# A change to a kernel

A Trainium2 kernel in raw Bass. Each change is traced through the code before it is run; then its result is given, and at the end why.

## The inputs

From the reference program:

~~~python
kernel_name = 'mk_pixart_seq_d1_seqx_r2_222b25'
~~~

The reference program's inputs, by name, type and shape:

~~~text
x: float32 [16, 256, 512]
cond_1024: float32 [16, 512]
ctx_1024: float32 [16, 256, 512]
L0_xcond_ln1_w: float32 [1024, 512]
L0_xcond_ln1_b: float32 [1024]
L0_xcond_ln2_w: float32 [1024, 512]
L0_xcond_ln2_b: float32 [1024]
L0_xcond_ln3_w: float32 [1024, 512]
L0_xcond_ln3_b: float32 [1024]
L0_xcond_qkv_w: float32 [1536, 512]
L0_xcond_sa_out_w: float32 [512, 512]
L0_xcond_q_w: float32 [512, 512]
L0_xcond_k_w: float32 [512, 512]
L0_xcond_v_w: float32 [512, 512]
L0_xcond_ca_out_w: float32 [512, 512]
L0_xcond_ffn_w1: float32 [2048, 512]
L0_xcond_ffn_b1: float32 [2048]
L0_xcond_ffn_w2: float32 [512, 2048]
L0_xcond_ffn_b2: float32 [512]
~~~

## The kernel

This version passes the check below. Parts that the changes do not touch are left out, as marked.

~~~python
from contextlib import ExitStack
import concourse.bass as bass
import numpy as np
from concourse import mybir
F32 = mybir.dt.float32
F32R = mybir.dt.float32r
ACT = mybir.ActivationFunctionType
ALU = mybir.AluOpType
AX = mybir.AxisListType
P = 128
EPS = 1e-5
ROPE_BASE = 10000.0
# ... lines 13 to 19 stand in the diff
BY_ACT = 2
NE = 3
def stage_order(B):
    N = 2 * B
    places = {}
    def put(place, *step):
        places.setdefault(place, []).append(step)
    def weight_rows(place, rows, gap, lead):
        for n, row in enumerate(rows):
            put(place + gap * n - lead, "w_load", *row)
            put(place + gap * n, "w_high", *row)
            put(place + gap * n + LOW, "w_low", *row)
    def layer_rows(layer, m):
        return [(layer, m, c) for c in range(KC)]
    def spread(first, count, units):
        last = {}
        for n, unit in enumerate(units):
            place = first + n * count // len(units)
            put(place, *unit)
            last[unit[:4]] = place
        return last
    def project(m, i, t):
        return [("project", m, i, t, c) for c in range(KC)]
    def turns(last):
        for step, place in last.items():
            put(place + 5, "rope_high", *step[1:])
            put(place + 7, "rope_low", *step[1:])
            put(place + 7, "spill", *step[1:])
    def shares(*stretches):
        last = {}
        for first, count, units in stretches:
            last.update(spread(first, count, units))
        return last
    for i in range(-1, N):
# ... lines 54 to 60 left out
        if ahead < N + 2:
# ... lines 62 to 66 left out
            for half in range(2):
                put(x_place + 3 * half, "turn_x", ahead, half)
                put(x_place + 2 + 3 * half, "x_high", ahead, half)
                put(x_place + 4 + 3 * half, "x_low", ahead, half)
        if ahead < N:
            if ahead >= B:
                put(p - 10, "ctx_load", ahead)
# ... lines 74 to 80 stand in the diff
                turns(shares((p + 46, 12, q[:4]), (p + 74, 10, q[4:])))
                shares((p + 96, 12, v[:4]), (p + 110, 14, v[4:]))
            else:
                turns(spread(p + 18, 11, k))
# ... lines 85 to 101 stand in the diff
                    put(p + begins[c], "early", c, j)
        if i == B - 2:
            weight_rows(p + 6, layer_rows(1, "k"), 3, 8)
# ... lines 105 to 125 stand in the diff
    for c, row in enumerate(rows["o"]):
# ... lines 127 to 133 stand in the diff
            yield ("x_load", 0)
    for row in rows["k"]:
        yield ("w_load", *row)
    for row in rows["q"]:
# ... lines 138 to 143 left out
    def split(m, cs, after=None):
# ... lines 145 to 150 left out
        for kind in ("rope_high", "rope_low", "spill"):
# ... lines 152 to 158 left out
    for half in range(2):
        yield ("turn_x", 0, half)
    for half in range(2):
# ... lines 162 to 168 left out
    early = [step for place in sorted(places) if place < -24 for step in places.pop(place)]
    turns_of_x = ("turn_x", "x_high", "x_low")
    yield from project("k", 0, 0)
    yield from (step for step in early if step[0] in ("stats", "norm"))
    yield from project("q", 0, 0)
    yield from (step for step in early if step[0] == "scale")
# ... lines 175 to 185 stand in the diff
    for place in sorted(place for place in places if place < 0):
        yield from places.pop(place)
    for t in range(T):
        yield from project("v", 0, t)
    HEADS = 16 * N
    for n in range(HEADS + LAG + 6):
# ... lines 192 to 203 left out
    yield ("store", N - 1)
def block_kernel(nc, x, condT, ctxT, lnT, lnb, attnT, w1T, b1, w2T, b2, cos, sin, pick, ident_in, x1, x2, out):
    B, L, D = x.shape
    H = 2 * pick.shape[1]
    HD = D // H
    HALF = HD // 2
    F = b1.shape[1] * P
    HG = H // 2
# ... lines 212 to 218 stand in the diff
    nth = {}
    for step in order:
        kinds[step[0]] = kinds.get(step[0], 0) + 1
        nth[step] = kinds[step[0]]
    products, raw_turn = {}, {}
    for step in order:
        if step[0] == "project" and step[4] == KC - 1:
            products[step[1:4]] = len(products) + 1
# ... lines 227 to 231 left out
    for m, i, t in products:
# ... lines 233 to 235 left out
            sums[i, t] = len(sums) + 1
    NW = 4
    slot_loads, turn = [0] * NW, 0
    for step in order:
        if step[0] == "w_load":
            slot = turn % NW
            turn += 1
        elif step[0] == "mod_load" and step[1]:
            slot = step[3]
        else:
            continue
        slot_loads[slot] += 1
        raw_turn[step] = (slot, slot_loads[slot])
    raw_before, held = {}, {}
    for step in order:
        if step in raw_turn:
            slot = raw_turn[step][0]
# ... lines 253 to 255 left out
    for step in order:
# ... lines 257 to 261 left out
    NB = 3
    score_users = [step for step in order if step[0] in ("scores", "weigh", "max_turn", "mix")]
    score_turn = {step: n for n, step in enumerate(score_users)}
    NS = 5
    with ExitStack() as whole:
        turned = {m: nc.dram_tensor(f"{m}_turned", (2, D, 2, L), F32, kind="Internal").ap() for m in "qk"}
        def sem(name):
            return whole.enter_context(nc.semaphore(name))
        def keep(name, shape, dt=F32):
            return whole.enter_context(nc.sbuf_tensor(name, shape, dt))
        ident = keep("ident", [P, P])
# ... lines 273 to 289 left out
        w_split = sem("w_split")
        with ExitStack() as stage:
            def sb(name, shape, dt=F32):
                return stage.enter_context(nc.sbuf_tensor(name, shape, dt))
            w_raw = sb("w_raw", [P, NW, D])
# ... lines 295 to 301 stand in the diff
            mv = sb("mv", [P, T, 2])
            rstd_in = sb("rstd_in", [P, T])
            rstd = sb("rstd", [P, T])
            xT = sb("xT", [P, KC, L])
            (x_hi, ctx_hi), (x_lo, ctx_lo) = ([both[:, n, :, :] for n in range(2)] for both in (xx_hi, xx_lo))
            rope_c = [sb(f"rope_c{n}", [P, 2, L]) for n in range(2)]
# ... lines 308 to 324 stand in the diff
            def psum(name, n):
                return stage.enter_context(nc.psum_tensor(name, [P, n, 512], F32))
            ps_s = psum("ps_s", NS)
            ps_g = psum("ps_g", NB)
            prob_row = prob.rearrange("p n t l -> p (n t l)")
            first_mods = [[prob_row[:, (KC * h + c) * D:(KC * h + c + 1) * D] for c in range(KC)] for h in range(2)]
            first_in = [[sem(f"first_mod_in{h}{part}") for part in range(2)] for h in range(2)]
# ... lines 332 to 342 stand in the diff
                                 "max_turned", "weigh_done", "mix_done", "rows_used"))
            mod_copied = sem("mod_copied")
            w_hi_done, x_full, x_hi_done, ctx_hi_done, rot_hi_done, v_done, maxes_copied, exp_done, total_done, log_done, o_hi_done = (
                sem(n) for n in ("w_hi_done", "x_full", "x_hi_done", "ctx_hi_done", "rot_hi_done", "v_done",
                                 "maxes_copied", "exp_done", "total_done", "log_done", "o_hi_done"))
# ... lines 348 to 360 stand in the diff
                return w[:, row, :].rearrange("p (s h d) -> p h s d", s=2, d=HALF)
            def bank(step):
                return bank_turn[step] % NB
# ... lines 364 to 382 left out
            def score_bank(step):
                return score_turn[step] % NS
# ... lines 385 to 400 left out
            def raw_row(layer, m, c):
                if (layer, m) == (0, "q"):
                    return first_q[c], first_q_in[c], 16
                slot, loads = raw_turn["w_load", layer, m, c]
# ... lines 405 to 424 left out
            def attention_tensor(eng):
                for step in order:
# ... lines 427 to 437 left out
                    elif kind == "mod":
# ... lines 439 to 442 left out
                        for c in range(KC):
                            if n:
                                slot, loads = raw_turn["mod_load", n, h, c]
# ... lines 446 to 450 left out
                            ins = eng.matmul(ps_g[c * 2 * B:(c + 1) * 2 * B, bank(step), :], cond_sb[:, c * B:(c + 2) * B], row,
                                             start=True, stop=True)
                        ins.then_inc(mod_done, 1)
                    elif kind == "mod_turn":
# ... lines 455 to 458 left out
                        for k in range(KC):
                            ins = eng.transpose(ps_g[:, bank(step), k * P:(k + 1) * P], mod_parts[n][:, k * P:(k + 1) * P], ident[:, :])
                        ins.then_inc(mod_turned, 1)
                    elif kind == "turn_x":
                        i, half = step[1:]
                        eng.wait_ge(x_normed, T * (i + 1))
                        for c in range(2):
                            for t in range(T):
                                k = 2 * half + c
                                ins = eng.transpose(ps_g[:, bank(step), c * L + t * P:c * L + (t + 1) * P],
                                                    xn[:, t, k * P:(k + 1) * P], ident[:, :])
                        ins.then_inc(x_turned, 1)
                    elif kind == "early":
                        row, j = 2 * step[1], step[2]
                        eng.wait_ge(w_split, nth["w_low", "ffn", row, 0])
                        for k in range(KC):
                            if k % 2 == 0:
                                eng.wait_ge(x_low_done, nth["x_low", N_ITEMS + j, k // 2])
                            for n, (w, xx) in enumerate(((w_hi, xx_hi), (w_lo, xx_hi), (w_hi, xx_lo))):
                                ins = eng.matmul(ps_g[:, bank(step), 0:L], w[:, row, k * P:(k + 1) * P], xx[:, j, k, :],
                                                 start=k == 0 and n == 0, stop=k == KC - 1 and n == 2)
                        ins.then_inc(early_done, 1)
                    elif kind == "project":
# ... lines 482 to 486 left out
                        eng.wait_ge(w_split, nth["w_low", layer, m, c])
                        hi, lo = sides(m, i)
                        for j, (a, w) in enumerate(((hi, w_hi), (hi, w_lo), (lo, w_hi))):
                            if m in "vo":
                                ins = eng.matmul(ps_g[:, b, :], a[:, c, t * P:(t + 1) * P], w[:, row, :],
                                                 start=c == 0 and j == 0, stop=c == KC - 1 and j == 2)
                                continue
                            for s in range(2):
                                ins = eng.matmul(ps_g[:, b, s * L:(s + 1) * L], w[:, row, (T * s + t) * P:(T * s + t + 1) * P], a[:, c, :],
                                                 start=c == 0 and j == 0 and s == 0, stop=c == KC - 1 and j == 2, skip_group_check=True)
# ... lines 497 to 538 stand in the diff
                                    n = OH * (KC * i + c) + j
                                    ins = eng.matmul(ps_s[j * HD:(j + 1) * HD, b, cols],
                                                     v_sb[i % NV][:, k, c * P + j * HD:c * P + (j + 1) * HD],
                                                     prob[:, n % NP, k, :], start=k == 0, stop=k == T - 1)
# ... lines 543 to 550 stand in the diff
                    kind = step[0]
                    if kind == "w_high":
                        layer, m, c = step[1:]
                        raw, loaded, value = raw_row(layer, m, c)
                        row = m if layer == "ffn" else MATS.index(m) * KC + c
                        eng.wait_ge(loaded, value)
                        if layer == 1:
                            used = nth["project", m, B - 1, 1, c] - products[m, B - 1, 1]
                            if c == KC - 1:
                                eng.wait_ge(product_done, products[m, B - 1, 1])
# ... lines 561 to 574 left out
                    elif kind == "turn_x":
# ... lines 576 to 584 left out
                        for c in range(2):
                            k = 2 * half + c
                            ins = eng.activation(xT[:, k, :], ps_g[:, bank(step), c * L:(c + 1) * L], ACT.Identity,
                                                 bias=gb[:, layer, KC + k, b:b + 1], scale=gb[:, layer, k, b:b + 1])
                        ins.then_inc(x_full, 1)
                    elif kind == "x_high":
                        i, half = step[1:]
                        eng.wait_ge(x_full, nth[step])
                        if i >= 2 and half == 0:
                            eng.wait_ge(product_done, x_users(i))
                        ks = slice(2 * half, 2 * half + 2)
                        eng.activation(sides("q", i)[0][:, ks, :], xT[:, ks, :], ACT.Copy).then_inc(x_hi_done, 1)
                    elif kind == "ctx_split":
                        i = step[1]
                        eng.wait_ge(ctx_in, 16 * (i - B + 1))
                        before, readers = (i - 1, "kv") if i > B else (i - 2, "qkv")
                        eng.wait_ge(product_done, max(products[m, before, t] for m in readers for t in range(T)))
# ... lines 602 to 614 stand in the diff
                        if n > NT:
# ... lines 616 to 645 stand in the diff
                        if n >= NP:
                            eng.wait_ge(mix_done, (n - NP) // OH + 1)
                        eng.activation(prob[:, n % NP, :, :].rearrange("p t l -> p (t l)"), ps_s[:, score_bank(step), :],
                                       ACT.Exp).then_inc(exp_done, 1)
                    elif kind == "o_split":
                        G = step[1]
                        i, g = divmod(G, 2)
                        eng.wait_ge(mix_done, 2 * (G + 1))
                        if i and g == 0:
                            eng.wait_ge(product_done, products["o", i - 1, 1])
                        eng.activation(o_hi[:, 2 * g:2 * g + 2, :], ps_s[:, score_bank(("mix", G)), :].rearrange("p (c l) -> p c l", l=L),
                                       ACT.Copy).then_inc(o_hi_done, 1)
                eng.preload_act_table_set("gelu_and_others")
            def attention_vector(eng):
# ... lines 660 to 662 left out
                for step in order:
# ... lines 664 to 686 left out
                    elif kind == "mod_add":
# ... lines 688 to 691 left out
                        mine = gb[:, n, h * KC:(h + 1) * KC, :]
                        of_chunk = ps_g[:, bank(("mod_turn", n, h)), :].rearrange("p (k c b) -> p k b c", c=KC, b=2 * B)
                        before = ln_b[:, n, h * KC:(h + 1) * KC].unsqueeze(2).broadcast_to([P, KC, B])
                        eng.tensor_reduce(mine, of_chunk[:, :, 0:B, :], AX.X, ALU.add).then_inc(mod_summed, 1)
                        eng.wait_ge(mod_summed, nth[step])
                        if h == 0:
                            eng.scalar_tensor_tensor(mine, mine, 1.0, before, ALU.add, ALU.add).then_inc(mod_added, 1)
                        else:
                            eng.tensor_tensor(mine, mine, before, ALU.add).then_inc(mod_added, 1)
                    elif kind == "w_low":
                        layer, m, c = step[1:]
                        raw = raw_row(layer, m, c)[0]
                        row = m if layer == "ffn" else MATS.index(m) * KC + c
# ... lines 705 to 716 stand in the diff
                        b = bank(("project", m, i, t, 0))
                        if n == 1:
                            eng.wait_ge(small_in["cos"], 16)
                            eng.wait_ge(small_in["sin"], 16)
                        eng.wait_ge(product_done, products[m, i, t])
                        if n > 2:
                            eng.wait_ge(rot_lo_done, n - 2)
                        pair = ps_g[:, b, :].rearrange("p (s l) -> p s l", s=2)
                        eng.tensor_tensor(rope_c[n % 2][:, :, :], pair, cos_sb[:, :].unsqueeze(1).broadcast_to([P, 2, L]),
                                          ALU.mult).then_inc(cos_done, 1)
                        if n > 1:
# ... lines 728 to 733 stand in the diff
                        if t == 0:
                            eng.wait_ge(res_in, 16 * (i + 1))
                        eng.tensor_tensor(res[:, t, :], ps_g[:, bank(("project", "o", i, t, 0)), :], res[:, t, :],
                                          ALU.add).then_inc(res_added, 1)
                    elif kind == "early":
                        c, j = step[1:]
                        eng.wait_ge(early_done, nth[step])
                        eng.tensor_copy(early_hidden(c)[:, j * L:(j + 1) * L], ps_g[:, bank(step), 0:L]).then_inc(early_kept, 1)
                    elif kind == "scores":
                        n = step[1]
# ... lines 744 to 765 stand in the diff
                        eng.wait_ge(o_hi_done, G + 1)
                        chunks = slice(2 * (G % 2), 2 * (G % 2) + 2)
                        eng.tensor_tensor(o_lo[:, chunks, :], ps_s[:, score_bank(("mix", G)), :].rearrange("p (c l) -> p c l", l=L),
                                          o_hi[:, chunks, :].bitcast(F32), ALU.subtract).then_inc(o_lo_done, 1)
                    elif kind == "turn_x" and step[1] >= BY_ACT:
                        i, half = step[1:]
                        layer, b = divmod(i, B)
                        if half == 0:
                            eng.wait_ge(mod_added, nth["mod_add", layer, 1])
                            if i < B or i >= N_ITEMS:
                                eng.wait_ge(x_low_done, nth["x_low", i - 1, 1])
                            else:
                                eng.wait_ge(ctx_low_done, 2 * (i - B + 1))
                        eng.wait_ge(x_turned, nth[step])
                        for c in range(2):
                            k = 2 * half + c
# ... lines 782 to 792 stand in the diff
                    kind = step[0]
                    if kind == "norm":
                        i = step[1]
                        eng.wait_ge(norm_var, i + 1)
                        if i:
                            eng.wait_ge(x_normed, T * i)
                        eng.tensor_tensor(rstd[:, :], rstd_in[:, :], neg_half[:, 0:T], ALU.pow).then_inc(rstd_done, 1)
                    elif kind == "x_low":
# ... lines 801 to 804 left out
                        eng.tensor_tensor(lo[:, ks, :], xT[:, ks, :], hi[:, ks, :].bitcast(F32), ALU.subtract).then_inc(x_low_done, 1)
# ... lines 806 to 825 left out
            def attention_sync(eng):
# ... lines 827 to 834 left out
                for step in order:
# ... lines 836 to 840 left out
                    elif kind == "mod_load":
# ... lines 842 to 848 left out
                        slot = raw_turn[step][0]
# ... lines 850 to 855 left out
                    elif kind == "w_load":
                        layer, m, c = step[1:]
                        slot = raw_turn[step][0]
                        if left := raw_left(step):
                            eng.wait_ge(*left)
                        if layer == "ffn":
                            eng.dma_start(hidden_view(m, w_raw[:, slot, :]), hidden_row(m)).then_inc(raw_in[slot], 16)
                        else:
                            eng.dma_start(w_raw[:, slot, :],
                                          attnT[layer, MATS.index(m), c * P:(c + 1) * P, :]).then_inc(raw_in[slot], 16)
                    elif kind == "ctx_load":
                        i = step[1]
                        eng.wait_ge(x_low_done, nth["x_low", i - 1, 1])
                        eng.dma_start(xT[:, :, :], ctxT[i - B].rearrange("(c p) l -> p c l", p=P)).then_inc(ctx_in, 16)
                    elif kind == "spill":
# ... lines 871 to 877 stand in the diff
                        eng.wait_ge(rot_lo_done, n)
                        eng.dma_start(out_to[1], rot_lo[:, n % NT, :, :].bitcast(F32)).then_inc(spilled[m][t], 16)
# ... lines 880 to 902 stand in the diff
                        if i:
                            eng.wait_ge(x_out, 16 * i)
                        eng.dma_start(res[:, :, :], (x1 if layer else x)[b].rearrange("(t p) d -> p t d", p=P)).then_inc(res_in, 16)
                    elif kind == "store":
                        i = step[1]
                        layer, b = divmod(i, B)
# ... lines 909 to 916 left out
        with ExitStack() as stage:
            def sb(name, shape, dt=F32):
                return stage.enter_context(nc.sbuf_tensor(name, shape, dt))
# ... lines 920 to 922 left out
            PER = U // L
            PAIRS = FC // 2
            W_PLACE = {1: 0, 2: 1, 4: 2, 5: 3, 6: 4, 7: 5, 3: 6}
            X_PLACE = {n: n - 1 for n in range(1, 8)}
# ... lines 927 to 929 left out
            X_ORDER = (1, 2, 3, 7, 5, 6, 4)
# ... lines 931 to 934 left out
            NR = 4
# ... lines 936 to 955 left out
            ps_y = stage.enter_context(nc.psum_tensor("ps_y", [P, UT, 512], F32))
            ps_h = stage.enter_context(nc.psum_tensor("ps_h", [P, 4, 512], F32))
# ... lines 958 to 1038 left out
            def bank(p, n):
                return BANK[n] if n in BANK else 3 * (p % 2)
# ... lines 1041 to 1054 left out
            def turned(u, j, half):
                return 2 * (PER * (u - 1) + j) + half + 1
            def hidden_tensor(eng):
                ahead = pairs_begun = 0
                for step in hidden:
                    if step[0] == "turn":
# ... lines 1061 to 1068 left out
                        for c in range(2):
                            for t in range(T):
                                k = 2 * half + c
                                ins = eng.transpose(ps_h[:, 2, c * L + t * P:c * L + (t + 1) * P], xn[:, t, k * P:(k + 1) * P], ident[:, :])
                        ins.then_inc(fx_turned, 1)
                    elif step[0] == "up":
# ... lines 1075 to 1082 left out
                        for j, (w, xx, k) in enumerate(products_of):
                            ins = eng.matmul(ps_h[:, c % 2, :].rearrange("p (j l) -> p j l", l=L), w[:, k * P:(k + 1) * P], xx[:, :, k, :],
# ... lines 1085 to 1429 left out
def kernel(x, cond_1024, ctx_1024, L0_xcond_ln1_w, L0_xcond_ln1_b, L0_xcond_ln2_w, L0_xcond_ln2_b,
# ... lines 1431 to 1435 left out
    B, L, D = a["x"].shape
    half = 16
    cos, sin = rope_tables(L, half)
# ... lines 1439 to 1456 left out
        "pick": np.tile(np.eye(D // (2 * half) // 2, dtype=np.float32), (2, 1)),
# ... lines 1458 to 1461 left out
    ins = [nc.dram_tensor(f"in_{n}", v.shape, mybir.dt.from_np(v.dtype), kind="ExternalInput").ap() for n, v in arrays.items()]
# ... lines 1463 to 1467 left out
~~~

## The check

Each version is built for the chip and then run in the instruction-level simulator with its race detector on. The run must end, and the outputs must be finite and agree with the reference within bounds. A version can fail by a data race, a semaphore race, a deadlock, NaN or inf, wrong values, a read of memory that it has not written, or a refusal by the build. The simulator fills memory that was never written with NaN and refuses most reads of bytes that still belong to an earlier tile.

## Change 1, to the kernel above

~~~diff
--- before.py
+++ after.py
@@ -13,7 +13,7 @@
 MATS = "qkvo"
 KC = 4
 T = 2
-LAG = 8
+LAG = 13
 WARM_START, WARM_X = 14, 14
 LOW = 5
 EARLY = 8
@@ -74,7 +74,7 @@
                 put(p + 6, "ctx_split", ahead)
             k, q, v = (project(m, ahead, 0) + project(m, ahead, 1) for m in "kqv")
             if ahead < B:
-                turns(shares((p + 29, 6, k[:4]), (p + 46, 7, k[4:])))
+                turns(spread(p + 29, 13, k))
                 spread(p + 66, 11, v)
             elif ahead == N - 1:
                 turns(shares((p + 29, 7, k[:4]), (p + 60, 12, k[4:])))
@@ -85,17 +85,17 @@
                 if ahead == B:
                     spread(p + 46, 7, v)
                 else:
-                    shares((p + 29, 6, v[:4]), (p + 46, 7, v[4:]))
+                    spread(p + 29, 13, v)
             if ahead < N - 1:
-                turns(spread(p + 53, 13, q))
+                turns(spread(p + 42, 13, q))
         if i >= 1:
-            put(p + (14 if i == N - 1 else 20), "res_load", i - 1)
-            spread(p + 37, 9, [("project", "o", i - 1, t, c) for cs in (range(KC - 1), (KC - 1,)) for t in range(T) for c in cs])
-            put(p + 48, "store", i - 1)
+            put(p + 32, "res_load", i - 1)
+            spread(p + 55, 9, [("project", "o", i - 1, t, c) for cs in (range(KC - 1), (KC - 1,)) for t in range(T) for c in cs])
+            put(p + 66, "store", i - 1)
         if i == N - 1:
-            put(p + 52, "res_load", i)
+            put(p + 68, "res_load", i)
             for c in range(KC - 1):
-                spread(p + (58, 66, 83)[c], 6, [("project", "o", i, t, c) for t in range(T)])
+                spread(p + (73, 81, 98)[c], 6, [("project", "o", i, t, c) for t in range(T)])
         if i == N - 1:
             for j, begins in enumerate(((28, 31, 34), (49, 56, 86))):
                 for c in range(NE):
@@ -105,21 +105,17 @@
             weight_rows(p + 19, layer_rows(1, "q"), 3, 8)
             weight_rows(p + 31, layer_rows(1, "v"), 3, 8)
         if i == B:
-            weight_rows(p + 48, layer_rows(1, "o"), 3, 8)
+            weight_rows(p + 66, layer_rows(1, "o"), 3, 8)
         if i == N - 2:
             weight_rows(p + 45, [("ffn", k, 0) for k in (0, 2, 4, 1, 3, 5, 6, 7)], 5, 15)
     for G in range(2 * N):
-        for half in range(2):
-            put(24 * G + 12 * half + 12, "log", G, half)
-            put(24 * G + 12 * half + 13, "max_split", G, half)
-            put(24 * G + 12 * half + 19, "max_turn", G, half)
-            put(24 * G + 12 * half + 20, "max_copy", G, half)
-            put(24 * G + 12 * half + 23, "max_spread", G, half)
-        if G:
-            put(24 * G - 20, "stack", "k", G)
-            put(24 * G - 17, "stack", "q", G)
+        for n, kind in ((24, "log"), (25, "max_split"), (30, "max_turn"), (31, "max_copy"), (32, "max_rows")):
+            put(24 * G + n, kind, G)
+    for quad in range(2, 4 * N):
+        put(12 * quad - 20, "stack", "k", quad)
+        put(12 * quad - 17, "stack", "q", quad)
     for G in range(2 * N):
-        place = 3 * (8 * G + LAG + 9) + 2
+        place = 3 * (8 * G + LAG + 8) + 2
         for n, kind in enumerate(("mix", "o_split", "o_low")):
             put(place + n, kind, G)
     rows = {m: layer_rows(0, m) for m in MATS}
@@ -127,7 +123,7 @@
         put(4 * c + 4, "w_high", *row)
         put(4 * c + 4 + LOW, "w_low", *row)
     yield ("warm", WARM_START)
-    yield ("pick",)
+    yield ("ones",)
     for h in range(2):
         yield ("mod_load", 0, h, None)
         if h == 0:
@@ -175,11 +171,13 @@
     yield from rotated("k", 0)
     yield from project("k", 0, 1)
     yield from rotated("q", 0)
-    yield ("stack", "k", 0)
+    for quad in range(2):
+        yield ("stack", "k", quad)
     yield from (step for step in early if step[0] in turns_of_x)
     yield from project("q", 0, 1)
     yield from rotated("k", 1)
-    yield ("stack", "q", 0)
+    for quad in range(2):
+        yield ("stack", "q", quad)
     yield from split("v", range(KC), "o")
     yield from rotated("q", 1)
     yield ("b1_load",)
@@ -212,7 +210,7 @@
     FC = F // P
     ROWS = 3 * HD
     OH = 4
-    MROWS = ROWS + 2 * OH
+    MROWS = ROWS + 2
     N_ITEMS = 2 * B
     order = list(stage_order(B))
     kinds = {}
@@ -295,7 +293,6 @@
             ln_b = sb("ln_b", [P, 3, 2 * KC])
             cond_sb = sb("cond_sb", [P, (KC + 1) * B])
             cos_sb = sb("cos_sb", [P, L])
-            pick_sb = sb("pick_sb", [P, OH])
             sin_sb = sb("sin_sb", [P, L])
             xn = sb("xn", [P, T, D])
             stats = sb("stats", [P, T, 6])
@@ -308,17 +305,18 @@
             rope_s = sb("rope_s", [P, 2, L])
             NT = 2
             rot_hi, rot_lo = (sb(f"rot_{part}", [P, NT, 2, L], F32R) for part in ("hi", "lo"))
-            NG = 3
-            qT = sb("qT", [MROWS, NG, HG, L], F32R)
-            kT = sb("kT", [MROWS, NG, HG, L], F32R)
+            NQ = 6
+            qT = sb("qT", [MROWS, NQ, OH, L], F32R)
+            kT = sb("kT", [MROWS, NQ, OH, L], F32R)
             NV = 3
             v_sb = [sb(f"v_sb{n}", [P, T, D]) if n == (N_ITEMS - 1) % NV else v_kept[(N_ITEMS - 2 - n) % NV == 0] for n in range(NV)]
             neg_max = [sb(f"neg_max{n}", [P, T, HG]) for n in range(2)]
             total = [sb(f"total{n}", [P, T, HG]) for n in range(2)]
-            log_sb = [sb(f"log_sb{n}", [P, T, OH]) for n in range(2)]
-            shift = sb("shift", [P, T, OH])
-            max_parts = sb("max_parts", [P, T, MROWS])
-            NP = 10
+            log_sb = sb("log_sb", [P, T, HG])
+            shift = sb("shift", [P, T, HG])
+            max_parts = sb("max_parts", [P, T, ROWS])
+            max_rows = [sb(f"max_rows{n}", [2 * HG, L], F32R) for n in range(2)]
+            NP = 9
             prob = sb("prob", [P, NP, T, L])
             o_hi = sb("o_hi", [P, KC, L], F32R)
             o_lo = sb("o_lo", [P, KC, L], F32R)
@@ -332,11 +330,12 @@
             first_q = [v_sb[1 + c // 2][:, c % 2, :] for c in range(KC)]
             first_q_in = [sem(f"first_q_in{c}") for c in range(KC)]
             mod_parts = [prob_row[:, 2 * KC * D:(2 * KC + 1) * D], w_raw[:, 0, :], w_raw[:, 0, :]]
-            small_in = {name: sem(f"{name}_in") for name in ("cond", "lnb", "ident", "pick", "cos", "sin")}
+            small_in = {name: sem(f"{name}_in") for name in ("cond", "lnb", "ident", "cos", "sin")}
             x_in, res_in, ctx_in = (sem(n) for n in ("x_in", "res_in", "ctx_in"))
             raw_in = [sem(f"raw_in{n}") for n in range(NW)]
             spilled = {m: [sem(f"spilled_{m}{t}") for t in range(T)] for m in "qk"}
-            stack_in = {m: [sem(f"stack_{m}{n}") for n in range(2)] for m in "qk"}
+            stack_in = {m: [sem(f"stack_{m}{n}") for n in range(4)] for m in "qk"}
+            max_rows_in = [sem(f"max_rows_in{n}") for n in range(2)]
             STACKS = {"q": 2, "k": 3}
             mod_done, mod_turned, x_turned, product_done, scores_done, max_turned, weigh_done, mix_done, rows_used = (
                 sem(n) for n in ("mod_done", "mod_turned", "x_turned", "product_done", "scores_done",
@@ -348,13 +347,13 @@
             parts_cleared = sem("parts_cleared")
             cond_padded = sem("cond_padded")
             early_done, early_kept = sem("early_done"), sem("early_kept")
-            constants_set, picked, mod_summed, mod_added, norm_stats, norm_means, norm_var, x_normed, x_low_done, ctx_low_done = (
-                sem(n) for n in ("constants_set", "picked", "mod_summed", "mod_added", "norm_stats", "norm_means", "norm_var",
+            constants_set, ones_set, mod_summed, mod_added, norm_stats, norm_means, norm_var, x_normed, x_low_done, ctx_low_done = (
+                sem(n) for n in ("constants_set", "ones_set", "mod_summed", "mod_added", "norm_stats", "norm_means", "norm_var",
                                  "x_normed", "x_low_done", "ctx_low_done"))
             cos_done, rope_taken, max_done, shift_done, max_hi_done, max_split, o_lo_done, res_added = (
                 sem(n) for n in ("cos_done", "rope_taken", "max_done", "shift_done", "max_hi_done",
                                  "max_split", "o_lo_done", "res_added"))
-            rstd_done, rope_added, rot_lo_done, maxes_spread = (sem(n) for n in ("rstd_done", "rope_added", "rot_lo_done", "maxes_spread"))
+            rstd_done, rope_added, rot_lo_done = (sem(n) for n in ("rstd_done", "rope_added", "rot_lo_done"))
             def by_halves(w, row, m):
                 if m not in ("q", "k"):
                     return w[:, row, :]
@@ -497,42 +496,41 @@
                         ins.then_inc(product_done if c == KC - 1 else rows_used, 1)
                     elif kind == "scores":
                         n = step[1]
-                        G, j = divmod(n, HG)
+                        quad, j = divmod(n, OH)
                         if j == 0:
                             for m in "kq":
-                                eng.wait_ge(stack_in[m][G % 2], 16 * STACKS[m] * (G // 2 + 1))
+                                eng.wait_ge(stack_in[m][quad % 4], 16 * STACKS[m] * (quad // 4 + 1))
                         for t in range(T):
-                            ins = eng.matmul(ps_s[:, score_bank(step), t * L:(t + 1) * L], qT[0:ROWS, G % NG, j, t * P:(t + 1) * P],
-                                             kT[0:ROWS, G % NG, j, :], start=True, stop=True)
+                            ins = eng.matmul(ps_s[:, score_bank(step), t * L:(t + 1) * L], qT[0:ROWS, quad % NQ, j, t * P:(t + 1) * P],
+                                             kT[0:ROWS, quad % NQ, j, :], start=True, stop=True)
                         ins.then_inc(scores_done, 1)
                     elif kind == "max_turn":
-                        G, half = step[1:]
-                        eng.wait_ge(max_split, nth[step])
-                        if G == 0:
-                            eng.wait_ge(parts_cleared, 1)
+                        G = step[1]
+                        eng.wait_ge(max_split, G + 1)
                         for t in range(T):
-                            ins = eng.transpose(ps_s[0:MROWS, score_bank(step), t * P:(t + 1) * P],
-                                                max_parts[:, t, :], ident[:, :])
+                            ins = eng.transpose(ps_s[0:2 * HG, score_bank(step), t * P:(t + 1) * P],
+                                                max_parts[:, t, 0:2 * HG], ident[:, :])
                         ins.then_inc(max_turned, 1)
                     elif kind == "weigh":
                         n = step[1]
-                        G, j = divmod(n, HG)
-                        if j % OH < 2:
-                            eng.wait_ge(maxes_spread if j % OH else maxes_copied, nth["max_turn", G, j // OH])
+                        quad, j = divmod(n, OH)
+                        if n % HG == 0:
+                            G = n // HG
+                            eng.wait_ge(max_rows_in[G % 2], 16 * 2 * (G // 2 + 1))
                         if n == 0:
-                            eng.wait_ge(picked, 2 * NG)
+                            eng.wait_ge(ones_set, 1)
                         for t in range(T):
-                            ins = eng.matmul(ps_s[:, score_bank(step), t * L:(t + 1) * L], kT[:, G % NG, j, t * P:(t + 1) * P],
-                                             qT[:, G % NG, j, :], start=True, stop=True)
+                            ins = eng.matmul(ps_s[:, score_bank(step), t * L:(t + 1) * L], kT[:, quad % NQ, j, t * P:(t + 1) * P],
+                                             qT[:, quad % NQ, j, :], start=True, stop=True)
                         ins.then_inc(weigh_done, 1)
                     elif kind == "mix":
                         G = step[1]
                         i, g = divmod(G, 2)
                         b = score_bank(step)
-                        eng.wait_ge(exp_done, HG * (G + 1))
                         if g == 0:
                             eng.wait_ge(v_done, values[i, 1])
                         for c in (2 * g, 2 * g + 1):
+                            eng.wait_ge(exp_done, OH * (KC * i + c + 1))
                             cols = slice((c % 2) * L, (c % 2 + 1) * L)
                             for k in range(T):
                                 for j in range(OH):
@@ -543,8 +541,6 @@
                             ins.then_inc(mix_done, 1)
             def attention_scalar(eng):
                 eng.preload_act_table_set("natural_log_exp_and_others")
-                for s in range(2):
-                    eng.dma_start(pick_sb[ROWS + s * OH:ROWS + (s + 1) * OH, :], pick[0:OH, 0:OH]).then_inc(small_in["pick"], 16)
                 eng.dma_start(ident[:, :], ident_in).then_inc(small_in["ident"], 16)
                 eng.dma_start(ln_b[:, :, :], lnb).then_inc(small_in["lnb"], 16)
                 for step in order:
@@ -602,13 +598,6 @@
                         for half in range(2):
                             ks = slice(2 * half, 2 * half + 2)
                             eng.activation(ctx_hi[:, ks, :], xT[:, ks, :], ACT.Copy).then_inc(ctx_hi_done, 1)
-                    elif kind == "project" and step[1] == "v" and step[4] == KC - 1:
-                        i, t = step[2:4]
-                        eng.wait_ge(product_done, products["v", i, t])
-                        if i >= NV and t == 0:
-                            eng.wait_ge(mix_done, KC * (i - NV + 1))
-                        eng.activation(v_sb[i % NV][:, t, :], ps_g[:, bank(("project", "v", i, t, 0)), :],
-                                       ACT.Copy).then_inc(v_done, 1)
                     elif kind == "rope_high":
                         n = ropes[step[1:]]
                         eng.wait_ge(rope_added, n)
@@ -616,30 +605,39 @@
                             eng.wait_ge(*rot_free(n))
                         eng.activation(rot_hi[:, n % NT, :, :], rope_c[n % 2][:, :, :], ACT.Copy).then_inc(rot_hi_done, 1)
                     elif kind == "max_copy":
-                        G, half = step[1:]
-                        step = ("max_turn", G, half)
-                        eng.wait_ge(max_turned, nth[step])
-                        if G >= NG:
-                            eng.wait_ge(weigh_done, HG * (G - NG) + OH * (half + 1))
-                        eng.activation(qT[ROWS:MROWS, G % NG, OH * half, :], ps_s[ROWS:MROWS, score_bank(step), 0:L],
+                        G = step[1]
+                        eng.wait_ge(max_turned, G + 1)
+                        if G >= 2:
+                            eng.wait_ge(max_rows_in[G % 2], 16 * 2 * (G // 2))
+                        eng.activation(max_rows[G % 2][:, :], ps_s[0:2 * HG, score_bank(("max_turn", G)), 0:L],
                                        ACT.Copy).then_inc(maxes_copied, 1)
+                    elif kind == "max_rows":
+                        G = step[1]
+                        eng.wait_ge(maxes_copied, G + 1)
+                        if G >= NQ // 2:
+                            eng.wait_ge(weigh_done, HG * (G - NQ // 2 + 1))
+                        first = 2 * G % NQ
+                        for s in range(2):
+                            into = qT[ROWS + s:ROWS + s + 1, first:first + 2, :, :]
+                            eng.dma_start(into.rearrange("p g h l -> p (g h) l").bitcast(F32),
+                                          max_rows[G % 2][s * HG:(s + 1) * HG, :].bitcast(F32)).then_inc(max_rows_in[G % 2], 16)
                     elif kind == "total":
                         n = step[1]
                         G, j = divmod(n, HG)
                         eng.wait_ge(max_done, n + 1)
                         if j == 0 and G >= 2:
-                            eng.wait_ge(log_done, 2 * (G - 1))
+                            eng.wait_ge(log_done, G - 1)
                         scores = ps_s[:, score_bank(("scores", n)), :]
                         for t in range(T):
                             ins = eng.activation(scores[:, t * L:(t + 1) * L], scores[:, t * L:(t + 1) * L], ACT.Exp,
                                                  bias=neg_max[G % 2][:, t, j:j + 1], accum_out=total[G % 2][:, t, j:j + 1])
                         ins.then_inc(total_done, 1)
                     elif kind == "log":
-                        G, half = step[1:]
-                        eng.wait_ge(total_done, HG * G + OH * (half + 1))
-                        if nth[step] > 2:
-                            eng.wait_ge(shift_done, nth[step] - 2)
-                        eng.activation(log_sb[half][:, :, :], total[G % 2][:, :, OH * half:OH * (half + 1)], ACT.Ln).then_inc(log_done, 1)
+                        G = step[1]
+                        eng.wait_ge(total_done, HG * (G + 1))
+                        if G:
+                            eng.wait_ge(shift_done, G)
+                        eng.activation(log_sb[:, :, :], total[G % 2][:, :, :], ACT.Ln).then_inc(log_done, 1)
                     elif kind == "weigh":
                         n = step[1]
                         eng.wait_ge(weigh_done, n + 1)
@@ -705,12 +703,8 @@
                         eng.wait_ge(w_hi_done, nth[step])
                         eng.tensor_tensor(by_halves(w_lo, row, m), raw, by_halves(w_hi, row, m).bitcast(F32),
                                           ALU.subtract).then_inc(w_split, 1)
-                    elif kind == "pick":
-                        eng.wait_ge(small_in["pick"], 2 * 16)
-                        for r in range(NG):
-                            for half in range(2):
-                                eng.tensor_copy(kT[ROWS:MROWS, r, OH * half:OH * (half + 1), :],
-                                                pick_sb[ROWS:MROWS, :].unsqueeze(2).broadcast_to([2 * OH, OH, L])).then_inc(picked, 1)
+                    elif kind == "ones":
+                        eng.memset(kT[ROWS:MROWS, :, :, :].bitcast(F32), 1.0).then_inc(ones_set, 1)
                     elif kind == "project" and step[1] in "qk" and step[4] == KC - 1:
                         m, i, t = step[1:4]
                         n = ropes[m, i, t]
@@ -728,6 +722,12 @@
                             eng.wait_ge(rope_added, n - 1)
                         eng.tensor_tensor(rope_s[:, :, :], pair[:, ::-1, :], sin_sb[:, :].unsqueeze(1).broadcast_to([P, 2, L]),
                                           ALU.mult).then_inc(rope_taken, 1)
+                    elif kind == "project" and step[1] == "v" and step[4] == KC - 1:
+                        i, t = step[2:4]
+                        eng.wait_ge(product_done, products["v", i, t])
+                        if i >= NV and t == 0:
+                            eng.wait_ge(mix_done, KC * (i - NV + 1))
+                        eng.tensor_copy(v_sb[i % NV][:, t, :], ps_g[:, bank(("project", "v", i, t, 0)), :]).then_inc(v_done, 1)
                     elif kind == "project" and step[1] == "o" and step[4] == KC - 1:
                         i, t = step[2:4]
                         eng.wait_ge(product_done, products["o", i, t])
@@ -744,22 +744,21 @@
                         G, j = divmod(n, HG)
                         eng.wait_ge(scores_done, n + 1)
                         if j == 0 and G >= 2:
-                            eng.wait_ge(max_split, 2 * (G - 1))
+                            eng.wait_ge(max_split, G - 1)
                         eng.tensor_reduce(neg_max[G % 2][:, :, j], ps_s[:, score_bank(step), :].rearrange("p (t l) -> p t l", l=L),
                                           AX.X, ALU.max, negate=True).then_inc(max_done, 1)
                     elif kind == "max_split":
-                        G, half = step[1:]
-                        eng.wait_ge(max_done, HG * G + OH * (half + 1))
-                        if nth[step] > 1:
-                            eng.wait_ge(max_turned, nth[step] - 1)
-                        eng.wait_ge(log_done, nth[step])
-                        mine = neg_max[G % 2][:, :, OH * half:OH * (half + 1)]
-                        eng.tensor_tensor(shift[:, :, :], mine, log_sb[half][:, :, :], ALU.subtract).then_inc(shift_done, 1)
-                        eng.wait_ge(shift_done, nth[step])
-                        eng.tensor_reduce(max_parts[:, :, ROWS:ROWS + OH].bitcast(F32R), shift[:, :, :].unsqueeze(3), AX.X,
+                        G = step[1]
+                        eng.wait_ge(max_done, HG * (G + 1))
+                        if G:
+                            eng.wait_ge(max_turned, G)
+                        eng.wait_ge(log_done, G + 1)
+                        eng.tensor_tensor(shift[:, :, :], neg_max[G % 2][:, :, :], log_sb[:, :, :], ALU.subtract).then_inc(shift_done, 1)
+                        eng.wait_ge(shift_done, G + 1)
+                        eng.tensor_reduce(max_parts[:, :, 0:HG].bitcast(F32R), shift[:, :, :].unsqueeze(3), AX.X,
                                           ALU.max).then_inc(max_hi_done, 1)
-                        eng.wait_ge(max_hi_done, nth[step])
-                        eng.tensor_tensor(max_parts[:, :, ROWS + OH:MROWS], shift[:, :, :], max_parts[:, :, ROWS:ROWS + OH],
+                        eng.wait_ge(max_hi_done, G + 1)
+                        eng.tensor_tensor(max_parts[:, :, HG:2 * HG], shift[:, :, :], max_parts[:, :, 0:HG],
                                           ALU.subtract).then_inc(max_split, 1)
                     elif kind == "o_low":
                         G = step[1]
@@ -782,11 +781,6 @@
                             ins = eng.tensor_scalar(xT[:, k, :], ps_g[:, bank(step), c * L:(c + 1) * L],
                                                     gb[:, layer, k, b:b + 1], gb[:, layer, KC + k, b:b + 1], ALU.mult, ALU.add)
                         ins.then_inc(x_full, 1)
-                    elif kind == "max_spread":
-                        G, half = step[1:]
-                        eng.wait_ge(maxes_copied, nth[step])
-                        rows = qT[ROWS:MROWS, G % NG, OH * half:OH * (half + 1), :]
-                        eng.tensor_copy(rows[:, 1:OH, :], rows[:, 0:1, :].broadcast_to([2 * OH, OH - 1, L])).then_inc(maxes_spread, 1)
             def attention_gpsimd(eng):
                 eng.wait_ge(constants_set, 1)
                 for step in order:
@@ -871,7 +865,8 @@
                         m, i, t = step[1:]
                         n = ropes[m, i, t]
                         if i >= 2:
-                            eng.wait_ge(stack_in[m][t], 16 * STACKS[m] * (i - 1))
+                            for quad in (2 * t, 2 * t + 1):
+                                eng.wait_ge(stack_in[m][quad], 16 * STACKS[m] * (i - 1))
                         out_to = turned[m][i % 2, T * t * P:T * (t + 1) * P].rearrange("(p d) s l -> s p d l", d=2)
                         eng.wait_ge(rot_hi_done, n)
                         eng.dma_start(out_to[0], rot_hi[:, n % NT, :, :].bitcast(F32)).then_inc(spilled[m][t], 16)
@@ -880,23 +875,23 @@
                     elif kind == "b1_load":
                         eng.dma_start(b1_sb[:, :], b1).then_inc(b1_in, 16)
                     elif kind == "stack":
-                        m, G = step[1:]
-                        i, g = divmod(G, 2)
-                        eng.wait_ge(spilled[m][g], 32 * (i + 1))
-                        if G >= NG:
-                            eng.wait_ge(weigh_done, HG * (G - NG + 1))
-                        heads = turned[m][i % 2][g * HG * HD:(g + 1) * HG * HD]
+                        m, quad = step[1:]
+                        i, n = divmod(quad, 4)
+                        eng.wait_ge(spilled[m][n // 2], 32 * (i + 1))
+                        if quad >= NQ:
+                            eng.wait_ge(weigh_done, OH * (quad - NQ + 1))
+                        heads = turned[m][i % 2][n * OH * HD:(n + 1) * OH * HD]
                         if m == "q":
-                            eng.dma_start(qT[0:2 * HD, G % NG, :, :].bitcast(F32),
-                                          heads.rearrange("(h d) s l -> (d s) h l", d=HD)).then_inc(stack_in[m][g], 16)
-                            eng.dma_start(qT[2 * HD:ROWS, G % NG, :, :].bitcast(F32),
-                                          heads[:, 0].rearrange("(h d) l -> d h l", d=HD)).then_inc(stack_in[m][g], 16)
+                            eng.dma_start(qT[0:2 * HD, quad % NQ, :, :].bitcast(F32),
+                                          heads.rearrange("(h d) s l -> (d s) h l", d=HD)).then_inc(stack_in[m][n], 16)
+                            eng.dma_start(qT[2 * HD:ROWS, quad % NQ, :, :].bitcast(F32),
+                                          heads[:, 0].rearrange("(h d) l -> d h l", d=HD)).then_inc(stack_in[m][n], 16)
                         else:
                             for s in range(2):
-                                eng.dma_start(kT[s:2 * HD:2, G % NG, :, :].bitcast(F32),
-                                              heads[:, 0].rearrange("(h d) l -> d h l", d=HD)).then_inc(stack_in[m][g], 16)
-                            eng.dma_start(kT[2 * HD:ROWS, G % NG, :, :].bitcast(F32),
-                                          heads[:, 1].rearrange("(h d) l -> d h l", d=HD)).then_inc(stack_in[m][g], 16)
+                                eng.dma_start(kT[s:2 * HD:2, quad % NQ, :, :].bitcast(F32),
+                                              heads[:, 0].rearrange("(h d) l -> d h l", d=HD)).then_inc(stack_in[m][n], 16)
+                            eng.dma_start(kT[2 * HD:ROWS, quad % NQ, :, :].bitcast(F32),
+                                          heads[:, 1].rearrange("(h d) l -> d h l", d=HD)).then_inc(stack_in[m][n], 16)
                     elif kind == "res_load":
                         i = step[1]
                         layer, b = divmod(i, B)
~~~

### Trace

1. The diff in order:
- `LAG` goes from 8 to 13; `project` k, q, v and o, `res_load` and `store` move to new places.
- `log`, `max_split`, `max_turn` and `max_copy` run once per G; `max_rows` is new and `max_spread` is gone. `stack` works per quad, and `mix` is at `3 * (8 * G + LAG + 8) + 2`.
- The `pick` step becomes `ones`. `MROWS` goes from ROWS + 8 to ROWS + 2, and `pick_sb` is gone.
- `qT` and `kT` become `[MROWS, 6, OH, L]`; `log_sb`, `shift`, `max_parts` and `max_rows` are reshaped or new; `NP` goes from 10 to 9.
- `stack_in` has four semaphores per matrix; `max_rows_in` and `ones_set` are new; `picked` and `maxes_spread` are gone.
- TensorE waits change in scores, max_turn, weigh and mix. The v evacuation moves from ScalarE to VectorE. Spill waits on two quads.

2. Sizes. `pick` is built from `np.eye(D // 32 // 2)`; `D` is 512 (one bank row), so H = 16, HG = 8, HD = 32, ROWS = 96, MROWS = 98. `of_chunk` splits 512 as (k c b) with b = 2B, so 2B = 32, B = 16, N = 32. L = 256. `qT` per partition was 3·8·256 words and is now 6·4·256, the same 24 KiB. `prob` loses 2 KiB, `max_rows` adds 2 KiB in all, and the other changes are small. Space closes.

3. Does the preload over `prob` still fit with `NP = 9`? `prob_row` has 9·512 = 4608 words. `first_mods` ends at (4 + 3 + 1)·512 = 4096, and `mod_parts[0]` is `[4096:4608]`. It fits exactly.

4. Who writes rows 96 and 97? For `kT`, the `memset` of 1.0 on VectorE starts at partition 96, and weigh 0 waits `ones_set >= 1`. For `qT`, ScalarE issues two DMAs from `max_rows`, 8 rows of 256 words each, into `qT[96+s, first:first+2]`, which holds 2·4·256 = 2048 words. G = 0 gives first = 0; G = 2 gives 4; G = 3 gives 0; G = 63 gives 126 % 6 = 0. The quads are 2G and 2G + 1, so `quad % NQ` agrees. The two DMA sides differ in form ([1,8,256] against [8,256]) with equal counts; the Trainium skill does not say that this is refused.

5. Does the sum keep its meaning? Weigh multiplies `kT` rows 96 and 97 (ones) by `qT` rows 96 (high part) and 97 (low part). The transpose puts high parts at partitions 0:8 and low parts at 8:16, and s = 0, 1 picks them. The bias is high plus low, as intended.

6. Maximum chain. `max_split` G waits `log_done` G+1 and `max_turned` G. `log` G waits `shift_done` G before it overwrites the single `log_sb`. `total` at G ≥ 2 waits `log_done` G−1, so log G−2 has finished. `neg_max` waits `max_split` G−1, which closes slot G%2. `max_copy` at G = 2 waits `max_rows_in[0] >= 32`, the two DMAs of G = 0, before overwriting. The increments of G+2 start only after that wait, so neither stream is mixed. `max_rows` G = 3 waits `weigh_done >= 8`, heads 0–7, the readers of quads 0 and 1.

7. `max_turn` drops `parts_cleared`. It reads only columns 0:16, which `max_split` writes in full at each G. The clearing line is left out. Its engine and span cannot be read, so no race follows from what is printed.

8. Stacks. Quad 6 overwrites slot 0 after `weigh_done >= 4`, the four heads of quad 0; quad 127 waits 4·122 = 488. Scores wait on `stack_in[m][quad % 4]` for 16·STACKS·(quad//4 + 1), and each quad adds STACKS DMAs. Spill at i = 2 waits both quads of its t for one round, the readers of DRAM copy 0. The counts agree.

9. Order of places. `layer_rows(1, "k")` at `i == B - 2` shows that `ahead` is i + 2, and the o and mix places show p = 48i. For an item a below B, spill k at t = 0 is at p + 40 and its stack at p + 76. Spill q at t = 1 for the last item is at p + 88, its stack quad at p + 103. All spills precede their stacks. The last o step, p + 101, is below 3·(HEADS + LAG + 6) = p + 105.

10. `NP = 9`: exp of head 8G+9 waits `mix_done >= 2G+1`. Its weigh is at step 8G+9+LAG and the mix at step 8G+8+LAG, so mix is earlier on TensorE. Head 8G+8 waits only 2G, from the previous mix. Mix needs heads through 8G+7, issued before it.

11. Can the moved v evacuation block? It is now on VectorE with `eng.wait_ge(mix_done, KC * (i - NV + 1))`. For items 17 to 30, v t = 0 ends at place p + 33 and the awaited mix, G = 2i−1, is at 24G + 65 = p + 41. VectorE therefore stalls over about three heads. That mix waits the exp of head 16i−1, whose weigh is at step 16i+12. ScalarE is in order, so a cycle forms if the `total` of scores 16i+12 stands before that exp. The emission lines of the head loop are left out, so this does not follow from the print.

12. Other resources in that window: v t = 1 takes another `ps_g` bank, and q starts at p + 42, after the mix. With five score banks, mix reuses the bank of the weigh two steps back, freed by an exp that needs nothing VectorE does behind the stall, if scores precede weigh in a step. No printed line closes a cycle.

13. Legality: `activation` reads PSUM partitions 0:16 and writes SBUF from partition 0; an access that starts at partition 97 is made only by DMA; the v copy reads PSUM on VectorE. All are allowed. Mix waits exp counts 4(KC·i + c + 1), so c = 3 gives 16(i + 1), the whole item.

14. Weighing: no certain fault was found. The riskiest new access is the row DMA into `qT`, closed by `eng.wait_ge(max_rows_in[G % 2], 16 * 2 * (G // 2 + 1))`. The main residual risk is the VectorE stall of step 11, a deadlock if the hidden order is unfavourable. A pass is the forecast.

Verdict before the run: it passes the check (chance of passing: 66 in 100).

### Result

The version passed the check.

## Why change 1 passed

A near version failed with a data race:

~~~text
RaceCondition: Single-core race (core 0)
WRITE(w_raw) without proper synchronization with prior op READ(w_raw) that updates max_rows_in0 to 16, but this WRITE only waited on max_rows_in0 >= 0. Both are SDMA packets (numbered per (queue, engine) ring, over the whole run, in the order their producers registered them): prior is packets on HWDGE queue of Activation (qActDynamicHW) engines 0,1,2,3,4,5,6,7 (#4 on engine 0); current is packets on HWDGE queue of SP (qSPDynamicHW) engines 0,1,2,3,4,5,6,7,8,9,10,11,12,13,14,15 (#74 on engine 0): different DMA queues, and nothing but a waited semaphore orders packets across queues. Remedy: wait [cut]
[cut]
~~~

From that version to this one (the hunks that bear on the fault; 4 others are left out):

~~~diff
--- before.py
+++ after.py
@@ -237,5 +237,5 @@
     for step in order:
         if step[0] == "w_load":
-            slot = turn % (NW if turn < 3 * KC else NW - 1)
+            slot = turn % NW
             turn += 1
         elif step[0] == "mod_load" and step[1]:
@@ -316,6 +316,6 @@
             shift = sb("shift", [P, T, HG])
             max_parts = sb("max_parts", [P, T, ROWS])
-            max_rows = [w_raw[0:2 * HG, NW - 1, n * L:(n + 1) * L] for n in range(2)]
-            NP = 10
+            max_rows = [sb(f"max_rows{n}", [2 * HG, L], F32R) for n in range(2)]
+            NP = 9
             prob = sb("prob", [P, NP, T, L])
             o_hi = sb("o_hi", [P, KC, L], F32R)
@@ -610,7 +610,5 @@
                         if G >= 2:
                             eng.wait_ge(max_rows_in[G % 2], 16 * 2 * (G // 2))
-                        else:
-                            eng.wait_ge(w_split, nth["w_low", 0, "o", KC - 1])
-                        eng.activation(max_rows[G % 2].bitcast(F32R), ps_s[0:2 * HG, score_bank(("max_turn", G)), 0:L],
+                        eng.activation(max_rows[G % 2][:, :], ps_s[0:2 * HG, score_bank(("max_turn", G)), 0:L],
                                        ACT.Copy).then_inc(maxes_copied, 1)
                     elif kind == "max_rows":
@@ -623,5 +621,5 @@
                             into = qT[ROWS + s:ROWS + s + 1, first:first + 2, :, :]
                             eng.dma_start(into.rearrange("p g h l -> p (g h) l").bitcast(F32),
-                                          max_rows[G % 2][s * HG:(s + 1) * HG, :]).then_inc(max_rows_in[G % 2], 16)
+                                          max_rows[G % 2][s * HG:(s + 1) * HG, :].bitcast(F32)).then_inc(max_rows_in[G % 2], 16)
                     elif kind == "total":
                         n = step[1]
~~~

The easiest place to break is the storage of the new high and low maxima between `max_copy` and the two ScalarE-issued DMAs that read them. Here `max_rows` is its own tensor, `sb(f"max_rows{n}", [2 * HG, L], F32R)`, and its reuse waits `max_rows_in[G % 2]` for `16 * 2 * (G // 2)`: 32 at G = 2, both DMAs of G = 0.

The near version put it in `w_raw[0:2 * HG, NW - 1, ...]`. Its message names an Activation-queue READ of `w_raw` that raises `max_rows_in0` to 16, the first DMA of G = 0, and a later SP-queue WRITE of `w_raw` that had waited on that semaphore only for 0. The `NW - 1` modulus keeps `w_load` off slot 3 only from turn 12 on. A `mod_load` takes `slot = step[3]`, outside that modulus, so it is the likely writer; the message does not name the step.

The printed `w_load` waits only `raw_left(step)`, whose body is left out. The deciding rule is in the message and the Trainium skill's DMA page: different queues are ordered only by a waited completion semaphore. With private `max_rows`, weight loads no longer touch those bytes, so all slots may rotate by `turn % NW`.

On a chip. No chip run of this version is shown, and a pass in the simulator leaves that open.

The trace in hindsight. The forecast was right. Step 6 holds: `max_copy` at G = 2 waits 32, and `max_rows` G = 3 waits `weigh_done` 8; both recount. Step 2 gives `max_rows` its own 2 KiB but never states that no weight load shares it, which is the risk the near run exposes. Steps 7, 10, 11 and 12 rest partly on left-out lines: the `parts_cleared` writer, the emission order of the head loop, and the score bank order. The pass settles, for the simulator, that the stall of step 11 (wait at p + 33, mix at p + 41) closes no cycle, that the dropped `parts_cleared` wait races with nothing, and that the build takes the row DMA of step 4.

To carry over. When a small staging buffer is read by DMAs on one queue, check whether its bytes belong to a buffer that another queue refills, and whether every slot chooser of that buffer, not only the main rotation, avoids them or waits for the read's semaphore.
